# Expert dispatch scatter: completion semaphores and the number of indirect DMAs in flight

A Trainium2 kernel in raw Bass, reviewed for correctness before it was run.

## The reference

~~~python
import numpy as np
import jax
import jax.numpy as jnp
def _softmax(x, axis=-1):
    return jax.nn.softmax(x, axis=axis)
def _gelu(x):
    return jax.nn.gelu(x, approximate=True)
def _silu(x):
    return jax.nn.silu(x)
def _sigmoid(x):
    return jax.nn.sigmoid(x)
def _layernorm(x, axis=-1, eps=1e-05):
    m = jnp.mean(x, axis=axis, keepdims=True)
    v = jnp.var(x, axis=axis, keepdims=True)
    return (x - m) / jnp.sqrt(v + eps)
def _scatter_add(tgt, idx, src, axis=0):
    return tgt.at[idx].add(src)
def _segment_sum(src, seg, n):
    return jax.ops.segment_sum(src, seg, n)
kernel_name = 'mk_decoder_preln_d1_seqx_r4_f0cea7'
def setup_inputs(seed: int=0):
    np.random.seed(seed)
    _w = jnp.asarray
    def _rec_inputs():
        import jax
        import jax.numpy as jnp
        _rk = jax.random.key(seed)
        x = -0.000125 + 0.9999 * jax.random.normal(jax.random.fold_in(_rk, 1), (4, 1024, 256), jnp.float32)
        _lenS = 1024 - jax.random.randint(jax.random.fold_in(_rk, 7), (4,), 0, max(1, 1024 // 4) + 1, jnp.int32)
        _lenS2 = 77 - jax.random.randint(jax.random.fold_in(_rk, 8), (4,), 0, max(1, 77 // 4) + 1, jnp.int32)
        _ctx_768P = jax.random.normal(jax.random.fold_in(_rk, 11), (4, 16, 192), jnp.float32)
        _ctx_768c = jax.random.dirichlet(jax.random.fold_in(_rk, 511), 0.3 * jnp.ones((16,), jnp.float32), (4, 77))
        _ctx_768t = jnp.einsum('bsk,bkd->bsd', _ctx_768c, _ctx_768P)
        _ctx_768t = _ctx_768t * jax.lax.rsqrt(jnp.mean(jnp.square(_ctx_768t)) + 1e-12) * 0.953939
        ctx_768 = 0.00272024 + 0.999456 * (_ctx_768t + 0.3 * jax.random.normal(jax.random.fold_in(_rk, 611), (4, 77, 192), jnp.float32))
        return (x, ctx_768)
    x, ctx_768 = _rec_inputs()
    def _L0_attn_setup():
        import jax, jax.numpy as jnp
        import numpy as np
        B, T, D_MODEL = (2, 128, 256)
        D_INNER, D_HEAD, D_CONV = (512, 64, 4)
        N_HEADS, D_STATE = (32, 32)
        DT_MIN, DT_MAX, K_MAX, EPS = (0.0001, 0.1, 0.5, 1e-08)
        def _forward(x, W_in, dw_weight, dw_bias, W_bc, W_out, skip, A_log, dt_bias):
            Bsz, Tlen, D = x.shape
            DI, K = dw_weight.shape
            H, N = A_log.shape
            DH = DI // H
            proj = jnp.einsum('btd,od->bto', x, W_in)
            gate = proj[..., :DI]
            value_raw = proj[..., DI:2 * DI]
            params = proj[..., 2 * DI:].reshape(Bsz, Tlen, H, 2)
            xp = jnp.pad(value_raw, ((0, 0), (K - 1, 0), (0, 0)))
            conv = dw_bias + sum((xp[:, k:k + Tlen, :] * dw_weight[:, k] for k in range(K)))
            value = jax.nn.silu(conv)
            dt = jnp.clip(jax.nn.softplus(params[..., 0] + dt_bias), DT_MIN, DT_MAX)
            kd = K_MAX * jax.nn.sigmoid(params[..., 1])
            A = jnp.exp(A_log)
            bc = jnp.einsum('bti,oi->bto', value, W_bc).reshape(Bsz, Tlen, H, 4, N)
            bc = bc / (jnp.sqrt(jnp.sum(bc * bc, axis=-1, keepdims=True)) + EPS)
            Bz, Bx, Cz, Cx = (bc[..., 0, :], bc[..., 1, :], bc[..., 2, :], bc[..., 3, :])
            u = value.reshape(Bsz, Tlen, H, DH)
            def step(carry, inp):
                z, s = carry
                u_t, dt_t, k_t, Bz_t, Bx_t, Cz_t, Cx_t = inp
                dtE = dt_t[:, :, None, None]
                S = 1.0 / (1.0 + dt_t[..., None] * k_t[..., None] + (dt_t * dt_t)[..., None] * A)
                z = S[..., None] * (z - dtE * A[None, :, :, None] * s + dtE * (Bz_t[..., None] * u_t[:, :, None, :]))
                s = s + dtE * z + dtE * (Bx_t[..., None] * u_t[:, :, None, :])
                y = jnp.einsum('bhn,bhnd->bhd', Cz_t, z) + jnp.einsum('bhn,bhnd->bhd', Cx_t, s)
                return ((z, s), y)
            tm = lambda a: jnp.moveaxis(a, 1, 0)
            init = (jnp.zeros((Bsz, H, N, DH), x.dtype), jnp.zeros((Bsz, H, N, DH), x.dtype))
            _, ys = jax.lax.scan(step, init, (tm(u), tm(dt), tm(kd), tm(Bz), tm(Bx), tm(Cz), tm(Cx)))
            y = jnp.moveaxis(ys, 0, 1).reshape(Bsz, Tlen, DI)
            y = (y + skip * value) * jax.nn.silu(gate)
            return jnp.einsum('bti,oi->bto', y, W_out)
        key = jax.random.key(seed)
        ks = jax.random.split(key, 8)
        n = lambda k, sh, s=1.0: jax.random.normal(k, sh, jnp.float32) * s
        return {'x': n(ks[0], (B, T, D_MODEL)), 'W_in': n(ks[1], (2 * D_INNER + N_HEADS * 2, D_MODEL), D_MODEL ** (-0.5)), 'dw_weight': n(ks[2], (D_INNER, D_CONV), D_CONV ** (-0.5)), 'dw_bias': n(ks[3], (D_INNER,), 0.1), 'W_bc': n(ks[4], (N_HEADS * 4 * D_STATE, D_INNER), D_INNER ** (-0.5)), 'W_out': n(ks[5], (D_MODEL, D_INNER), D_INNER ** (-0.5)), 'skip': jnp.ones((D_INNER,), jnp.float32), 'A_log': n(ks[6], (N_HEADS, D_STATE), 0.5), 'dt_bias': n(ks[7], (N_HEADS,), 0.5)}
    _L0_attn_all = _L0_attn_setup()
    _L0_attn_in = {k: v for k, v in _L0_attn_all.items() if k in ('W_in', 'dw_weight', 'dw_bias', 'W_bc', 'W_out', 'skip', 'A_log', 'dt_bias')}
    del _L0_attn_all
    def _L0_xattn_setup():
        import jax, jax.numpy as jnp
        import numpy as np
        N_HEADS = 16
        DIM_EMBED = 256
        DIM_CROSS = 192
        DIM_HEAD = DIM_EMBED // N_HEADS
        key = jax.random.key(seed)
        ks = jax.random.split(key, 10)
        B, Sq, Sk = (8, 1024, 77)
        s_e = 1.0 / np.sqrt(DIM_EMBED)
        s_c = 1.0 / np.sqrt(DIM_CROSS)
        return {'x': jax.random.normal(ks[0], (B, Sq, DIM_EMBED), jnp.float32), 'y': jax.random.normal(ks[1], (B, Sk, DIM_CROSS), jnp.float32), 'wq': jax.random.normal(ks[2], (DIM_EMBED, DIM_EMBED), jnp.float32) * s_e, 'bq': jax.random.normal(ks[3], (DIM_EMBED,), jnp.float32) * 0.01, 'wk': jax.random.normal(ks[4], (DIM_CROSS, DIM_EMBED), jnp.float32) * s_c, 'bk': jax.random.normal(ks[5], (DIM_EMBED,), jnp.float32) * 0.01, 'wv': jax.random.normal(ks[6], (DIM_CROSS, DIM_EMBED), jnp.float32) * s_c, 'bv': jax.random.normal(ks[7], (DIM_EMBED,), jnp.float32) * 0.01, 'wo': jax.random.normal(ks[8], (DIM_EMBED, DIM_EMBED), jnp.float32) * s_e, 'bo': jax.random.normal(ks[9], (DIM_EMBED,), jnp.float32) * 0.01}
    _L0_xattn_all = _L0_xattn_setup()
    _L0_xattn_in = {k: v for k, v in _L0_xattn_all.items() if k in ('wq', 'bq', 'wk', 'bk', 'wv', 'bv', 'wo', 'bo')}
    del _L0_xattn_all
    def _L0_ffn_setup():
        import jax, jax.numpy as jnp
        import numpy as np
        D_MODEL = 256
        D_FF = 1024
        NUM_M = 2
        E_ROUTER = 8 * NUM_M - 1
        D_FF_R = D_FF // NUM_M
        TOP_K = NUM_M * 2 - 1
        B, T = (2, 512)
        def _expert_stack(x, W1, b1, W2, b2):
            h = jax.nn.gelu(jnp.einsum('btd,edf->ebtf', x, W1) + b1[:, None, None, :], approximate=False)
            return jnp.einsum('ebtf,efd->ebtd', h, W2) + b2[:, None, None, :]
        key = jax.random.key(seed)
        ks = jax.random.split(key, 12)
        s = lambda fan_in: 1.0 / np.sqrt(fan_in)
        x = jax.random.normal(ks[0], (B, T, D_MODEL), dtype=jnp.float32)
        sW1 = jax.random.uniform(ks[1], (1, D_MODEL, D_FF), jnp.float32, -s(D_MODEL), s(D_MODEL))
        sb1 = jax.random.uniform(ks[2], (1, D_FF), jnp.float32, -s(D_MODEL), s(D_MODEL))
        sW2 = jax.random.uniform(ks[3], (1, D_FF, D_MODEL), jnp.float32, -s(D_FF), s(D_FF))
        sb2 = jax.random.uniform(ks[4], (1, D_MODEL), jnp.float32, -s(D_FF), s(D_FF))
        rW1 = jax.random.uniform(ks[5], (E_ROUTER, D_MODEL, D_FF_R), jnp.float32, -s(D_MODEL), s(D_MODEL))
        rb1 = jax.random.uniform(ks[6], (E_ROUTER, D_FF_R), jnp.float32, -s(D_MODEL), s(D_MODEL))
        rW2 = jax.random.uniform(ks[7], (E_ROUTER, D_FF_R, D_MODEL), jnp.float32, -s(D_FF_R), s(D_FF_R))
        rb2 = jax.random.uniform(ks[8], (E_ROUTER, D_MODEL), jnp.float32, -s(D_FF_R), s(D_FF_R))
        gW = jax.random.uniform(ks[9], (D_MODEL, E_ROUTER), jnp.float32, -s(D_MODEL), s(D_MODEL))
        gb = jax.random.uniform(ks[10], (E_ROUTER,), jnp.float32, -s(D_MODEL), s(D_MODEL))
        return {'x': x, 'sW1': sW1, 'sb1': sb1, 'sW2': sW2, 'sb2': sb2, 'rW1': rW1, 'rb1': rb1, 'rW2': rW2, 'rb2': rb2, 'gW': gW, 'gb': gb}
    _L0_ffn_all = _L0_ffn_setup()
    _L0_ffn_in = {k: v for k, v in _L0_ffn_all.items() if k in ('sW1', 'sb1', 'sW2', 'sb2', 'rW1', 'rb1', 'rW2', 'rb2', 'gW', 'gb')}
    del _L0_ffn_all
    return {'x': x, 'ctx_768': ctx_768, 'L0_attn_W_in': _L0_attn_in['W_in'], 'L0_attn_dw_weight': _L0_attn_in['dw_weight'], 'L0_attn_dw_bias': _L0_attn_in['dw_bias'], 'L0_attn_W_bc': _L0_attn_in['W_bc'], 'L0_attn_W_out': _L0_attn_in['W_out'], 'L0_attn_skip': _L0_attn_in['skip'], 'L0_attn_A_log': _L0_attn_in['A_log'], 'L0_attn_dt_bias': _L0_attn_in['dt_bias'], 'L0_xattn_wq': _L0_xattn_in['wq'], 'L0_xattn_bq': _L0_xattn_in['bq'], 'L0_xattn_wk': _L0_xattn_in['wk'], 'L0_xattn_bk': _L0_xattn_in['bk'], 'L0_xattn_wv': _L0_xattn_in['wv'], 'L0_xattn_bv': _L0_xattn_in['bv'], 'L0_xattn_wo': _L0_xattn_in['wo'], 'L0_xattn_bo': _L0_xattn_in['bo'], 'L0_ffn_sW1': _L0_ffn_in['sW1'], 'L0_ffn_sb1': _L0_ffn_in['sb1'], 'L0_ffn_sW2': _L0_ffn_in['sW2'], 'L0_ffn_sb2': _L0_ffn_in['sb2'], 'L0_ffn_rW1': _L0_ffn_in['rW1'], 'L0_ffn_rb1': _L0_ffn_in['rb1'], 'L0_ffn_rW2': _L0_ffn_in['rW2'], 'L0_ffn_rb2': _L0_ffn_in['rb2'], 'L0_ffn_gW': _L0_ffn_in['gW'], 'L0_ffn_gb': _L0_ffn_in['gb']}
def reference(x, ctx_768, L0_attn_W_in, L0_attn_dw_weight, L0_attn_dw_bias, L0_attn_W_bc, L0_attn_W_out, L0_attn_skip, L0_attn_A_log, L0_attn_dt_bias, L0_xattn_wq, L0_xattn_bq, L0_xattn_wk, L0_xattn_bk, L0_xattn_wv, L0_xattn_bv, L0_xattn_wo, L0_xattn_bo, L0_ffn_sW1, L0_ffn_sb1, L0_ffn_sW2, L0_ffn_sb2, L0_ffn_rW1, L0_ffn_rb1, L0_ffn_rW2, L0_ffn_rb2, L0_ffn_gW, L0_ffn_gb):
    import jax
    import jax.numpy as jnp
    def _L0_attn_ref(x, W_in, dw_weight, dw_bias, W_bc, W_out, skip, A_log, dt_bias):
        import jax, jax.numpy as jnp
        import numpy as np
        B, T, D_MODEL = (2, 128, 256)
        D_INNER, D_HEAD, D_CONV = (512, 64, 4)
        N_HEADS, D_STATE = (32, 32)
        DT_MIN, DT_MAX, K_MAX, EPS = (0.0001, 0.1, 0.5, 1e-08)
        def _forward(x, W_in, dw_weight, dw_bias, W_bc, W_out, skip, A_log, dt_bias):
            Bsz, Tlen, D = x.shape
            DI, K = dw_weight.shape
            H, N = A_log.shape
            DH = DI // H
            proj = jnp.einsum('btd,od->bto', x, W_in)
            gate = proj[..., :DI]
            value_raw = proj[..., DI:2 * DI]
            params = proj[..., 2 * DI:].reshape(Bsz, Tlen, H, 2)
            xp = jnp.pad(value_raw, ((0, 0), (K - 1, 0), (0, 0)))
            conv = dw_bias + sum((xp[:, k:k + Tlen, :] * dw_weight[:, k] for k in range(K)))
            value = jax.nn.silu(conv)
            dt = jnp.clip(jax.nn.softplus(params[..., 0] + dt_bias), DT_MIN, DT_MAX)
            kd = K_MAX * jax.nn.sigmoid(params[..., 1])
            A = jnp.exp(A_log)
            bc = jnp.einsum('bti,oi->bto', value, W_bc).reshape(Bsz, Tlen, H, 4, N)
            bc = bc / (jnp.sqrt(jnp.sum(bc * bc, axis=-1, keepdims=True)) + EPS)
            Bz, Bx, Cz, Cx = (bc[..., 0, :], bc[..., 1, :], bc[..., 2, :], bc[..., 3, :])
            u = value.reshape(Bsz, Tlen, H, DH)
            def step(carry, inp):
                z, s = carry
                u_t, dt_t, k_t, Bz_t, Bx_t, Cz_t, Cx_t = inp
                dtE = dt_t[:, :, None, None]
                S = 1.0 / (1.0 + dt_t[..., None] * k_t[..., None] + (dt_t * dt_t)[..., None] * A)
                z = S[..., None] * (z - dtE * A[None, :, :, None] * s + dtE * (Bz_t[..., None] * u_t[:, :, None, :]))
                s = s + dtE * z + dtE * (Bx_t[..., None] * u_t[:, :, None, :])
                y = jnp.einsum('bhn,bhnd->bhd', Cz_t, z) + jnp.einsum('bhn,bhnd->bhd', Cx_t, s)
                return ((z, s), y)
            tm = lambda a: jnp.moveaxis(a, 1, 0)
            init = (jnp.zeros((Bsz, H, N, DH), x.dtype), jnp.zeros((Bsz, H, N, DH), x.dtype))
            _, ys = jax.lax.scan(step, init, (tm(u), tm(dt), tm(kd), tm(Bz), tm(Bx), tm(Cz), tm(Cx)))
            y = jnp.moveaxis(ys, 0, 1).reshape(Bsz, Tlen, DI)
            y = (y + skip * value) * jax.nn.silu(gate)
            return jnp.einsum('bti,oi->bto', y, W_out)
        return _forward(x, W_in, dw_weight, dw_bias, W_bc, W_out, skip, A_log, dt_bias)
    def _L0_xattn_ref(x, y, wq, bq, wk, bk, wv, bv, wo, bo):
        import jax, jax.numpy as jnp
        import numpy as np
        N_HEADS = 16
        DIM_EMBED = 256
        DIM_CROSS = 192
        DIM_HEAD = DIM_EMBED // N_HEADS
        B, Sq, E = x.shape
        H, D = (N_HEADS, DIM_HEAD)
        q = (x @ wq + bq).reshape(B, Sq, H, D).transpose(0, 2, 1, 3)
        k = (y @ wk + bk).reshape(B, -1, H, D).transpose(0, 2, 1, 3)
        v = (y @ wv + bv).reshape(B, -1, H, D).transpose(0, 2, 1, 3)
        scores = jnp.einsum('bhqd,bhkd->bhqk', q, k) / jnp.sqrt(jnp.asarray(D, x.dtype))
        attn = jax.nn.softmax(scores, axis=-1)
        out = jnp.einsum('bhqk,bhkd->bhqd', attn, v)
        out = out.transpose(0, 2, 1, 3).reshape(B, Sq, E)
        return out @ wo + bo
    def _L0_ffn_ref(x, sW1, sb1, sW2, sb2, rW1, rb1, rW2, rb2, gW, gb):
        import jax, jax.numpy as jnp
        import numpy as np
        D_MODEL = 256
        D_FF = 1024
        NUM_M = 2
        E_ROUTER = 8 * NUM_M - 1
        D_FF_R = D_FF // NUM_M
        TOP_K = NUM_M * 2 - 1
        B, T = (2, 512)
        def _expert_stack(x, W1, b1, W2, b2):
            h = jax.nn.gelu(jnp.einsum('btd,edf->ebtf', x, W1) + b1[:, None, None, :], approximate=False)
            return jnp.einsum('ebtf,efd->ebtd', h, W2) + b2[:, None, None, :]
        shared_enc = _expert_stack(x, sW1, sb1, sW2, sb2).sum(0)
        weights = jax.nn.softmax(x @ gW + gb, axis=-1)
        topv, topi = jax.lax.top_k(weights, TOP_K)
        gated = (jax.nn.one_hot(topi, E_ROUTER, dtype=weights.dtype) * topv[..., None]).sum(axis=-2)
        router_out = _expert_stack(x, rW1, rb1, rW2, rb2)
        router_enc = jnp.einsum('ebtd,bte->btd', router_out, gated)
        return shared_enc + router_enc + x
    x = x + _L0_attn_ref(_layernorm(x, axis=-1), L0_attn_W_in, L0_attn_dw_weight, L0_attn_dw_bias, L0_attn_W_bc, L0_attn_W_out, L0_attn_skip, L0_attn_A_log, L0_attn_dt_bias)
    x = x + _L0_xattn_ref(_layernorm(x, axis=-1), ctx_768, L0_xattn_wq, L0_xattn_bq, L0_xattn_wk, L0_xattn_bk, L0_xattn_wv, L0_xattn_bv, L0_xattn_wo, L0_xattn_bo)
    x = x + _L0_ffn_ref(_layernorm(x, axis=-1), L0_ffn_sW1, L0_ffn_sb1, L0_ffn_sW2, L0_ffn_sb2, L0_ffn_rW1, L0_ffn_rb1, L0_ffn_rW2, L0_ffn_rb2, L0_ffn_gW, L0_ffn_gb)
    return x
_drawn_inputs = setup_inputs
def setup_inputs(seed=0):
    import zlib
    import numpy as np
    out = dict(_drawn_inputs(seed))
    spreads = {'L0_attn_skip': (1.0, 0.2)}
    factors = {'L0_attn_dt_bias': 8.0,
     'L0_xattn_bq': 8.0,
     'L0_xattn_bk': 8.0,
     'L0_xattn_bv': 7.001,
     'L0_xattn_bo': 6.605,
     'L0_ffn_sb1': 8.0,
     'L0_ffn_sb2': 7.063,
     'L0_ffn_rW1': 2.923,
     'L0_ffn_rb1': 8.0,
     'L0_ffn_rW2': 2.766,
     'L0_ffn_rb2': 8.0,
     'L0_ffn_gW': 3.006,
     'L0_ffn_gb': 8.0}
    for name, (base, spread) in spreads.items():
        noise = np.random.default_rng([zlib.crc32(name.encode()), seed]).standard_normal(out[name].shape)
        drawn = base * np.exp(spread * noise) if base else spread * noise
        out[name] = jnp.asarray(drawn.astype(out[name].dtype))
    for name, factor in factors.items():
        out[name] = (out[name] * factor).astype(out[name].dtype)
    return out
~~~

## The kernel before

This version passed the check below.

Parts that the change does not touch are left out, as marked.

~~~python
from contextlib import ExitStack
import numpy as np
import concourse.bass as bass
from concourse import mybir
F32 = mybir.dt.float32
I32 = mybir.dt.int32
ALU = mybir.AluOpType
ACT = mybir.ActivationFunctionType
AX = mybir.AxisListType
P = 128
B, T, DM = 4, 1024, 256
NTOK = B * T
DI, H, N, DH = 512, 32, 32, 16
KCONV = 4
L = 64
CH = 4
UT = CH * L
NU = NTOK // UT
TT = UT // P
NT = NTOK // P
UPB = T // UT
G, J = 8, 4
LANES = G * CH
EPS_LN, EPS_BC = 1e-5, 1e-8
SMALLEST = 1e-30
DT_MIN, DT_MAX, Y_MAX = 1e-4, 0.1, 0.106
# ... lines 27 to 31 left out
def constants():
# ... lines 33 to 42 left out
    c["pick"] = np.tile(((np.arange(P) % 32)[:, None, None] == np.arange(4)[None, :, None]).astype(np.float32),
                        (1, 1, SK))
    c["onesz"] = np.tile((np.arange(32)[None] // DQ == np.arange(2)[:, None]).astype(np.float32)[None], (SK, 1, 1))
    c["allones"] = np.ones((P, P), np.float32)
    c["before"] = (np.arange(P)[:, None] < np.arange(P)[None]).astype(np.float32)
    c["thr"] = np.tile(np.arange(NTOK // RT, dtype=np.float32)[None] * RT, (P, 1))
# ... lines 49 to 52 left out
PT = 512
NPASS = NTOK // PT
PA = PT // P
PBANKS = 5
PAD = (KCONV - 1) * B
# ... lines 58 to 68 left out
PRING = projection_order()
PIDX = {k: i for i, k in enumerate(PRING)}
def projections(nc, d, x, st, wbc):
    with ExitStack() as ctx:
        def sb(name, shape, dt=F32):
            return ctx.enter_context(nc.sbuf_tensor("p_" + name, shape, dt))
        def ps(name, shape):
            return ctx.enter_context(nc.psum_tensor("pp_" + name, shape, F32))
        def sem(name):
            return ctx.enter_context(nc.semaphore("p_" + name))
# ... lines 79 to 87 left out
        rstd = sb("rstd", [P, NPASS, PA])
        xn = sb("xn", [P, 2, PA, DM])
        xnt = sb("xnt", [P, 2, 2, PT])
        vraw = sb("vraw", [P, 2, 4, PT + PAD])
# ... lines 92 to 98 left out
        NW = 4
# ... lines 100 to 165 left out
        def _(pe):
# ... lines 167 to 182 left out
            def normed_turned(u):
                pe.wait_ge(xn_ready, u + 1)
                for k in range(2):
                    o = put(("xT", u, k))
                    for a in range(PA):
                        mm = pe.transpose(o[:, a * P:(a + 1) * P], xn[:, u % 2, a, k * P:(k + 1) * P], ident[:])
                    mm.then_inc(ring_full, 1)
            def values(u):
# ... lines 191 to 286 left out
        def _(dve):
            V = nc.vector
# ... lines 289 to 308 left out
            def normed(u):
                if u >= 2:
                    dve.wait_ge(xnt_ready, 2 * (u - 1))
                for a in range(PA):
                    ins = V.tensor_scalar(xn[:, u % 2, a, :], xt[:, u, a, :], mv[:, u, a, 0:1], rstd[:, u, a:a + 1],
                                          ALU.subtract, ALU.mult)
                ins.then_inc(xn_ready, 1)
# ... lines 316 to 340 left out
GP = G // 2
UQ = NU // B
SLIDE = 25
TC = UT // 4
def mixer(nc, d, st, wbc, x, x1, x_out, ahead):
    with ExitStack() as ctx:
        def sb(name, shape, dt=F32):
            return ctx.enter_context(nc.sbuf_tensor(name, shape, dt))
        def ps(name, shape):
            return ctx.enter_context(nc.psum_tensor(name, shape, F32))
        def sem(name):
            return ctx.enter_context(nc.semaphore(name))
# ... lines 353 to 396 left out
        NW = 7
# ... lines 398 to 795 left out
        def _(dve):
            V = nc.vector
# ... lines 798 to 812 left out
            def spread(v):
                return v.unsqueeze(len(v.shape)).broadcast_to([*v.shape, DH])
            V.memset(pq[:], 1.0)
            V.memset(hc[:], 0.0)
# ... lines 817 to 1068 left out
def attention(nc, d, x, x1, wbc, x_out, ahead):
    st = {k: nc.dram_tensor(k + "_scratch", shape, dt).ap() for k, shape, dt in (
# ... lines 1071 to 1074 left out
SK, DC = 77, 192
DQ = DM // 16
XU = 512
XNU = NTOK // XU
XA = XU // P
XF = 3
class CrossOperands:
    def __init__(self, wbc, loaded):
# ... lines 1083 to 1087 left out
        def part(rows, *shape):
            n = int(np.prod(shape))
            v = self.spare[0:rows, taken[0]:taken[0] + n]
            taken[0] += n
            if len(shape) == 1:
                return v
            names = "abc"[:len(shape)]
            return v.rearrange(f"p ({' '.join(names)}) -> p {' '.join(names)}", **dict(zip(names, shape)))
        self.ident = part(P, P)
# ... lines 1097 to 1130 left out
XRING = cross_ring()
XIDX = {k: i for i, k in enumerate(XRING)}
def cross_attention(nc, x1, mv2, x_out, ahead):
    with ExitStack() as ctx:
        def sb(name, shape):
            return ctx.enter_context(nc.sbuf_tensor("x_" + name, shape, F32))
        def ps(name, shape):
            return ctx.enter_context(nc.psum_tensor("xp_" + name, shape, F32))
        def sem(name):
            return ctx.enter_context(nc.semaphore("x_" + name))
# ... lines 1141 to 1151 left out
        rstd = sb("rstd", [P, NT])
        xn = sb("xn", [P, XA, DM])
        xnt = sb("xnt", [P, 2, XU])
        qt = sb("qt", [P, 2, 2, XU])
# ... lines 1156 to 1165 left out
        NW = 20
# ... lines 1167 to 1203 left out
        def _(pe):
# ... lines 1205 to 1212 left out
            def normed_turned(u, k):
                pe.wait_ge(xn_ready, u + 1)
                o = put(("xT", u, k))
                for a in range(XA):
                    mm = pe.transpose(o[:, a * P:(a + 1) * P], xn[:, a, k * P:(k + 1) * P], ident[:])
                mm.then_inc(ring_full, 1)
            def queries(u, m):
# ... lines 1220 to 1318 left out
                valued(u, 2)
                valued(u, 3)
            for i in range(2):
                outputs(XNU - 1, i)
        @block.scalar
        def _(act):
            act.wait_ge(w_loaded, 16 * NW)
            act.wait_ge(set_ready, 2)
            def take(key):
                i = XIDX[key]
                act.wait_ge(ring_full, i + 1)
                return ring[:, i % 2, :]
            def roots(n0, n1, count):
                act.wait_ge(stat_ready, count)
                nc.scalar.activation(std[:, n0:n1], mv[:, n0:n1, 1], ACT.Sqrt, bias=epsln[:, 0:1]) \
                    .then_inc(std_ready, 1)
            def normed_turned(u, k):
                o = take(("xT", u, k))
                nc.scalar.copy(xnt[:, k, :], o).then_inc(xnt_ready, 1)
            def queries(u, m):
                o = take(("q", u, m))
                nc.scalar.activation(qt[:, u % 2, m, :], o, ACT.Identity, bias=bq[:, m:m + 1]).then_inc(qt_ready, 1)
            roots(0, XA, 1)
            for m in range(2):
                o = take(("kT", m))
                nc.scalar.activation(kraw[:, m].rearrange("p b s -> p (b s)"), o[:, 0:B * SK], ACT.Identity,
                                     bias=bk[:, m:m + 1]).then_inc(kraw_ready, 1)
            act.wait_ge(vz_zero, 1)
            for i in range(2):
                o = take(("v", i))
                for a in range(2):
                    v = o[0:SK, a * DM:(a + 1) * DM].rearrange("p (h q e) -> p h q e", q=2, e=DQ)
                    for q in range(2):
                        nc.scalar.copy(vz[:, 2 * i + a, q::2, q * DQ:(q + 1) * DQ], v[:, :, q, :]) \
                            .then_inc(vz_ready, 1)
            for k in range(2):
                normed_turned(0, k)
            for m in range(2):
                queries(0, m)
            roots(XA, XF * XA, 2)
            for u in range(XNU):
                if u == 1:
                    roots(XF * XA, NT, 3)
                if u + 1 < XNU:
                    for k in range(2):
                        normed_turned(u + 1, k)
                    for m in range(2):
                        queries(u + 1, m)
                o = take(("mT", u))
                nc.scalar.mul(mt[:], o, -1.0).then_inc(mt_ready, 1)
                for k in range(4):
                    act.wait_ge(st_full, 4 * u + k + 1)
                    if 4 * u + k >= 2:
                        act.wait_ge(o_done, 4 * u + k - 1)
                    for r in range(4):
                        nc.scalar.activation(pt[:, k % 2, r, :], sc[0:SK, r, :], ACT.Exp, scale=DQ ** -0.5) \
                            .then_inc(pt_ready, 1)
        @block.vector
        def _(dve):
            V = nc.vector
            chain = [0]
            def link(ins):
                chain[0] += 1
                ins.then_inc(chain_ready, 1)
                dve.wait_ge(chain_ready, chain[0])
            V.memset(epsln[:], EPS_LN).then_inc(set_ready, 1)
            V.memset(cb[DC - P:], 1.0).then_inc(set_ready, 1)
            V.memset(vz[:], 0.0).then_inc(vz_zero, 1)
            def stats(n0, n1):
                for n in range(n0, n1):
                    if n == 0:
                        dve.wait_ge(w_loaded, 16 * NW)
                    if n == XA:
                        dve.wait_ge(x_next, 16)
                    if n == XF * XA:
                        dve.wait_ge(x_in, 48)
                    ins = V.bn_stats(bst[:, n, :], xres[:, n, :])
                link(ins)
                for n in range(n0, n1):
                    ins = V.bn_aggr(mv[:, n, :], bst[:, n, :])
                ins.then_inc(stat_ready, 1)
            def roots(n0, n1, count):
                dve.wait_ge(std_ready, count)
                link(V.reciprocal(rstd[:, n0:n1], std[:, n0:n1]))
            def normed(u):
                if u > 0:
                    dve.wait_ge(ring_full, XIDX[("xT", u - 1, 1)] + 1)
                for a in range(XA):
                    n = XA * u + a
                    ins = V.tensor_scalar(xn[:, a, :], xres[:, n, :], mv[:, n, 0:1], rstd[:, n:n + 1],
                                          ALU.subtract, ALU.mult)
                ins.then_inc(xn_ready, 1)
                dve.wait_ge(xn_ready, u + 1)
                xr = xres[:, XA * u:XA * u + XA, :]
                link(V.tensor_tensor(xr, xr, bob[:].unsqueeze(1).broadcast_to([P, XA, DM]), ALU.add))
            def largest(u, a):
                dve.wait_ge(s_full, 4 * u + a + 1)
                if a == 0 and u > 0:
                    dve.wait_ge(ring_full, XIDX[("mT", u - 1)] + 1)
                V.tensor_reduce(mx[:, a, :, 0:4], sc[:, :, 0:4 * SK].rearrange("p r (q k) -> p r q k", q=4),
                                AX.X, ALU.max).then_inc(mx_ready, 1)
            def divided(u, m):
                dve.wait_ge(o_done, 4 * u + 2 * m + 2)
                link(V.reciprocal(rec[:], sump[:]))
                V.tensor_tensor(ot[:, u % 2, m, :], op[:], rec[:], ALU.mult).then_inc(ot_ready, 1)
            def residual(u, i):
                dve.wait_ge(ring_full, XIDX[("out", u, i)] + 1)
                n = XA * u + 2 * i
                V.tensor_tensor(xres[:, n:n + 2, :], ring[:, XIDX[("out", u, i)] % 2, :]
                                .rearrange("p (a m) -> p a m", a=2), xres[:, n:n + 2, :], ALU.add) \
                    .then_inc(x2_ready, 1)
            def next_stats(u, i, count):
                dve.wait_ge(x2_ready, 2 * u + i + count)
                n0, n1 = XA * u + 2 * i, XA * u + 2 * (i + count)
                for n in range(n0, n1):
                    ins = V.bn_stats(bst2[:, n, :], xres[:, n, :])
                link(ins)
                for n in range(n0, n1):
                    V.bn_aggr(mv2[:, n, :], bst2[:, n, :])
            stats(0, XA)
            V.memset(mx[:], 0.0)
            V.memset(rec[:], 0.0)
            roots(0, XA, 1)
            normed(0)
            for m in range(2):
                dve.wait_ge(kraw_ready, m + 1)
                for par in range(2):
                    V.tensor_scalar(kz[:, :, m, par, :], kraw[:, m], parity[:, par:par + 1], None, ALU.mult) \
                        .then_inc(kz_ready, 1)
            stats(XA, XF * XA)
            roots(XA, XF * XA, 2)
            normed(1)
            for u in range(XNU):
                for a in range(XA):
                    largest(u, a)
                if u > 0:
                    divided(u - 1, 1)
                if u == 0:
                    stats(XF * XA, NT)
                if u == 1:
                    roots(XF * XA, NT, 3)
                if u + 2 < XNU:
                    normed(u + 2)
                if u > 0:
                    residual(u - 1, 0)
                divided(u, 0)
                if u > 0:
                    residual(u - 1, 1)
                    next_stats(u - 1, 0, 2)
            divided(XNU - 1, 1)
            for i in range(2):
                residual(XNU - 1, i)
                next_stats(XNU - 1, i, 1)
NE, TOPK, FF = 15, 3, 512
RT = 256
NRT = (TOPK * NTOK + NE * (RT - 1)) // RT
NROW = (NRT + 2) * RT
XP = 24
XW = DM + 2
NFILL = 16
ZR = NROW // P // NFILL
NB = NTOK // 512
def experts(nc, d, xres, mv, out, xnt):
    with ExitStack() as ctx:
        def sb(name, shape, dt=F32):
            return ctx.enter_context(nc.sbuf_tensor("f_" + name, shape, dt))
        def ps(name, shape):
            return ctx.enter_context(nc.psum_tensor("fp_" + name, shape, F32))
        def sem(name):
            return ctx.enter_context(nc.semaphore("f_" + name))
        xg = nc.dram_tensor("xg_scratch", (NROW, XW), F32).ap()
        ident = sb("ident", [P, P])
        before = sb("before", [P, P])
        allones = sb("allones", [P, P])
        thr = sb("thr", [P, NTOK // RT])
        tids = sb("tids", [1, NRT + 2])
        padid = sb("padid", [P, ZR], I32)
        tokid = sb("tokid", [P, NT], I32)
        gw = sb("gw", [P, 2, 32])
        gb = sb("gb", [P, 1])
        bs1 = sb("bs1", [P, 2, 4])
        ws1 = sb("ws1", [P, 2, 2, FF])
        ws2 = sb("ws2", [P, 2, 4, DM])
        b1 = sb("b1", [P, 2, 4])
        b2 = sb("b2", [NE + 1, DM])
        w1 = sb("w1", [P, 2, 2, FF])
        w2 = sb("w2", [P, 2, 4, DM])
        epsln = sb("epsln", [P, 1])
        fill = sb("fill", [P, ZR, XW])
        std = sb("std", [P, NT])
        rstd = sb("rstd", [P, NT])
        xn = sb("xn", [P, NT, XW])
        lgt = sb("lgt", [P, 2, 512])
        lg = sb("lg", [P, NT, NE])
        mx = sb("mx", [P, NT])
        sm = sb("sm", [P, NT])
        pr = sb("pr", [P, NT, XP])
        top = sb("top", [P, NT, 8])
        rest = sb("rest", [P, NT, XP])
        mask = sb("mask", [P, NT, NE])
        gate = sb("gate", [P, NT, NE + 1])
        gnext = sb("gnext", [P, 2, 4, NE + 1])
        gt = sb("gt", [NE + 1, 2, 512])
        ct = sb("ct", [P, 2, NT, NE])
        off = sb("off", [P, NT + 1, NE])
        cmp_ = sb("cmp", [P, NE, NTOK // RT])
        incl = sb("incl", [P, NE + 1])
        ntl = sb("ntl", [P, NE])
        first = sb("first", [P, NE])
        sv = sb("sv", [P, NT, NE])
        s8 = sb("s8", [P, NT, 8])
        rowid = sb("rowid", [P, NT, TOPK], I32)
        eq = sb("eq", [P, NT, NE])
        gk = sb("gk", [P, TOPK, NT])
        tcmp = sb("tcmp", [1, NRT + 2, NE])
        tef = sb("tef", [1, NRT + 2])
        te = sb("te", [1, NRT + 2], I32)
        hT = sb("hT", [P, 2, 4, 512])
        xr = sb("xr", [P, 2, 2, XW])
        meta = sb("meta", [P, 2, 2, 2])
        xrt = sb("xrt", [P, 2, 2, RT])
        yr = sb("yr", [P, 2, 2, DM])
        hp = ps("h", [P, 4, 512])
        yp = ps("y", [P, 4, 512])
        w_loaded = sem("w_loaded")
        NW = 9
        ident_in = sem("ident_in")
        ws_in = sem("ws_in")
        eps_ready = sem("eps_ready")
        std_ready = sem("std_ready")
        fill_ready = sem("fill_ready")
        filled = sem("filled")
        xn_ready = sem("xn_ready")
        tok_ready = sem("tok_ready")
        xt_full = sem("xt_full")
        xnt_ready = sem("xnt_ready")
        lgt_full = sem("lgt_full")
        lgt_ready = sem("lgt_ready")
        lg_full = sem("lg_full")
        lg_ready = sem("lg_ready")
        cent_ready = sem("cent_ready")
        prob_ready = sem("prob_ready")
        step = sem("step")
        gate_ready = sem("gate_ready")
        cum_full = sem("cum_full")
        cum_ready = sem("cum_ready")
        te_ready = sem("te_ready")
        rowid_ready = sem("rowid_ready")
        gcol_ready = sem("gcol_ready")
        scattered = sem("scattered")
        gt_full = sem("gt_full")
        gnext_ready = sem("gnext_ready")
        gt_ready = sem("gt_ready")
        h_full = sem("h_full")
        h_ready = sem("h_ready")
        y_done = sem("y_done")
        b_done = sem("b_done")
        y_used = sem("y_used")
        acc_in = sem("acc_in")
        w_in = [sem(f"w_in{i}") for i in range(2)]
        xr_in = [sem(f"xr_in{i}") for i in range(2)]
        meta_ready = sem("meta_ready")
        xrt_full = sem("xrt_full")
        xrt_ready = sem("xrt_ready")
        hr_full = sem("hr_full")
        hr_ready = sem("hr_ready")
        yr_full = sem("yr_full")
        yr_ready = sem("yr_ready")
        yr_out = [sem(f"yr_out{i}") for i in range(2)]
        xgv = xg.rearrange("(t a p) m -> t p a m", a=2, p=P)
        accv = out.rearrange("(n p) m -> p n m", p=P)
        fv = xg.rearrange("(q p a) m -> q p (a m)", q=NFILL, p=P)
        block = ctx.enter_context(nc.Block())
        @block.sync
        def _(sp):
            sp.dma_start(ident[:], d["ident"]).then_inc(ident_in, 16)
            for dst, src in ((gw[:], d["gW"].rearrange("(k p) e -> p k e", p=P)), (gb[:], d["gb"]),
                             (before[:], d["before"]), (allones[:], d["allones"]), (thr[:], d["thr"]),
                             (tids[:], d["tids"]), (b2[:], d["b2"]), (padid[:], d["padid"]), (tokid[:], d["tokid"])):
                sp.dma_start(dst, src).then_inc(w_loaded, 16)
            for e in range(2):
                sp.dma_start(ws1[:, e], d["W1"][NE + e].rearrange("(k p) f -> p k f", p=P)).then_inc(ws_in, 16)
                sp.dma_start(ws2[:, e], d["W2"][NE + e].rearrange("(k p) f -> p k f", p=P)).then_inc(ws_in, 16)
                sp.dma_start(bs1[:, e], d["b1"][NE + e]).then_inc(ws_in, 16)
            sp.wait_ge(fill_ready, 1)
            for q in range(NFILL):
                sp.dma_start(fv[q], fill[:].rearrange("p a m -> p (a m)")).then_inc(filled, 16)
            def load_weights(t, par):
                e = sp.value_load(te[0:1, bass.ds(t, 1)], min_val=0, max_val=NE - 1)
                sp.dma_start(w1[:, par], d["W1"][bass.ds(e, 1)].rearrange("a (k p) f -> p (a k) f", p=P)) \
                    .then_inc(w_in[par], 16)
                sp.dma_start(w2[:, par], d["W2"][bass.ds(e, 1)].rearrange("a (k p) f -> p (a k) f", p=P)) \
                    .then_inc(w_in[par], 16)
                sp.dma_start(b1[:, par], d["b1"][bass.ds(e, 1)].rearrange("a p f -> p (a f)")).then_inc(w_in[par], 16)
            def load_rows(t, par):
                sp.dma_start(xr[:, par], xgv[t]).then_inc(xr_in[par], 16)
            sp.wait_ge(te_ready, 1)
            for par in range(2):
                load_weights(par, par)
            sp.wait_ge(scattered, 16 * NT * TOPK)
            for par in range(2):
                load_rows(par, par)
            for n, nb in enumerate([*range(2, NB), 0, 1]):
                sp.wait_ge(y_used, n + 3)
                sp.dma_start(accv[:, 4 * nb:4 * nb + 4, :], xres[:, 4 * nb:4 * nb + 4, :]).then_inc(acc_in, 16)
            with sp.Fori(0, NRT // 2) as i:
                for par in range(2):
                    t = 2 * i + par
                    sp.wait_ge(xrt_full, t + 1)
                    sp.wait_ge(meta_ready, t + 1)
                    load_rows(t + 2, par)
                    sp.wait_ge(yr_full, t + 3)
                    load_weights(t + 2, par)
            for par in range(2):
                sp.wait_ge(yr_out[par], 32 * (NRT // 2))
            for par in range(2):
                sp.wait_ge(xr_in[par], 16 * (NRT // 2) + 16)
                sp.wait_ge(w_in[par], 48 * (NRT // 2) + 48)
        @block.gpsimd
        def _(pool):
            pool.wait_ge(filled, 16 * NFILL)
            pool.wait_ge(xn_ready, NT)
            pool.wait_ge(tok_ready, 1)
            pool.wait_ge(rowid_ready, 1)
            for k in range(TOPK):
                if k > 0:
                    pool.wait_ge(scattered, 16 * NT * k)
                nc.gpsimd.tensor_copy(xn[:, :, DM + 1], gk[:, k, :]).then_inc(gcol_ready, 1)
                pool.wait_ge(gcol_ready, k + 1)
                for n in range(NT):
                    pool.indirect_dma_start(xg, bass.IndirectOffsetOnAxis(ap=rowid[:, n, k:k + 1], axis=0),
                                            xn[:, n, :], None).then_inc(scattered, 16)
            pool.wait_ge(acc_in, 16 * NB)
            for t in range(NRT):
                par = t % 2
                pool.wait_ge(yr_ready, t * 2 + 6)
                if t > 0:
                    pool.wait_ge(yr_out[1 - par], 32 * ((t + 1) // 2))
                for a in range(2):
                    pool.indirect_dma_start(
                        out, bass.IndirectOffsetOnAxis(ap=meta[:, par, a, 0:1].bitcast(I32), axis=0),
                        yr[:, par, a, :], None, bounds_check=NTOK - 1, oob_is_err=False,
                        compute_op=ALU.add).then_inc(yr_out[par], 16)
        @block.tensor
        def _(pe):
            pe.wait_ge(ident_in, 16)
            for i in range(NT):
                pe.wait_ge(xn_ready, i + 1)
                if i >= 2:
                    pe.wait_ge(xnt_ready, i - 1)
                for k in range(2):
                    mm = pe.transpose(hp[:, i % 2, k * P:(k + 1) * P], xn[:, i, k * P:(k + 1) * P], ident[:])
                mm.then_inc(xt_full, 1)
            pe.wait_ge(w_loaded, 16 * NW)
            for r in range(2):
                pe.wait_ge(xnt_ready, NT // 2 * (r + 1))
                for k in range(2):
                    for c in range(4):
                        t0 = (4 * r + c) * 512
                        mm = pe.matmul(yp[32 * c:32 * c + 32, 2 + r, :], gw[:, k, :], xnt[:, k, t0:t0 + 512],
                                       start=(k == 0), stop=(k == 1))
                mm.then_inc(lgt_full, 1)
            pe.wait_ge(ws_in, 96)
            def hidden(e, nb):
                s = 2 * nb + e
                for f in range(4):
                    if s > 0:
                        pe.wait_ge(h_ready, 4 * (s - 1) + f + 1)
                    for k in range(2):
                        mm = pe.matmul(hp[:, f, :], ws1[:, e, k, f * P:(f + 1) * P],
                                       xnt[:, k, nb * 512:(nb + 1) * 512], start=(k == 0), stop=(k == 1))
                    mm.then_inc(h_full, 1)
            def outputs(e, nb):
                pe.wait_ge(h_ready, 4 * (2 * nb + e) + 4)
                if e == 0 and nb >= 2:
                    pe.wait_ge(y_used, nb - 1)
                for a in range(4):
                    for f in range(4):
                        mm = pe.matmul(yp[:, 2 * (nb % 2) + a // 2, (a % 2) * DM:(a % 2 + 1) * DM],
                                       hT[:, e, f, a * P:(a + 1) * P], ws2[:, e, f, :],
                                       start=(e == 0 and f == 0 and a % 2 == 0), stop=(e == 1 and f == 3),
                                       skip_group_check=True)
                mm.then_inc(y_done, 1)
            def gates_turned(n, nb, bank):
                for a in range(4):
                    mm = pe.transpose(hp[0:NE + 1, bank, a * P:(a + 1) * P], gate[:, 4 * nb + a, :], ident[:])
                mm.then_inc(gt_full, 1)
            def gate_bias(n, nb, alone):
                pe.wait_ge(gt_ready, n + 1)
                for a in range(4):
                    mm = pe.matmul(yp[:, 2 * (nb % 2) + a // 2, (a % 2) * DM:(a % 2 + 1) * DM],
                                   gt[:, n % 2, a * P:(a + 1) * P], b2[:],
                                   start=(alone and a % 2 == 0), stop=True, skip_group_check=True)
                mm.then_inc(b_done, 1)
            hidden(0, 0)
            for r in range(2):
                pe.wait_ge(lgt_ready, r + 1)
                for a in range(4):
                    mm = pe.transpose(yp[:, r, a * P:(a + 1) * P], lgt[:, r, a * P:(a + 1) * P], ident[:])
                mm.then_inc(lg_full, 1)
            hidden(1, 0)
            pe.wait_ge(lg_ready, 2)
            outputs(0, 0)
            hidden(0, 1)
            outputs(1, 0)
            pe.wait_ge(gate_ready, 1)
            pe.wait_ge(h_ready, 12)
            flat = mask[:].rearrange("p n e -> p (n e)")
            pe.matmul(hp[:, 2, 0:NT * NE], before[:], flat, start=True, stop=True)
            pe.matmul(hp[:, 3, 0:NT * NE], allones[:], flat, start=True, stop=True).then_inc(cum_full, 1)
            pe.wait_ge(cum_ready, 2)
            hidden(1, 1)
            outputs(0, 1)
            def block_of_tokens(nb, bank, early):
                def tokens(k):
                    return xnt[:, k, bass.ds(nb * 512, 512)]
                def hidden_here(e):
                    for f in range(4):
                        if e == 1:
                            pe.wait_ge(h_ready, nb * 8 + (f + 1))
                        elif f == 3:
                            pe.wait_ge(gt_ready, nb - 1)
                        for k in range(2):
                            mm = pe.matmul(hp[:, f, :], ws1[:, e, k, f * P:(f + 1) * P], tokens(k),
                                           start=(k == 0), stop=(k == 1))
                        mm.then_inc(h_full, 1)
                def outputs_to(e, half):
                    for a in range(4):
                        for f in range(4):
                            mm = pe.matmul(yp[:, 2 * half + a // 2, (a % 2) * DM:(a % 2 + 1) * DM],
                                           hT[:, e, f, a * P:(a + 1) * P], ws2[:, e, f, :],
                                           start=(e == 0 and f == 0 and a % 2 == 0), stop=(e == 1 and f == 3),
                                           skip_group_check=True)
                    mm.then_inc(y_done, 1)
                pe.wait_ge(h_ready, nb * 8)
                pe.wait_ge(gnext_ready, nb - 1)
                for a in range(4):
                    mm = pe.transpose(hp[0:NE + 1, 3, a * P:(a + 1) * P], gnext[:, bank, a, :], ident[:])
                mm.then_inc(gt_full, 1)
                hidden_here(0)
                outputs_to(1, 1 - bank)
                if not early:
                    pe.wait_ge(gt_ready, nb - 2)
                    for a in range(4):
                        mm = pe.matmul(yp[:, 2 * (1 - bank) + a // 2, (a % 2) * DM:(a % 2 + 1) * DM],
                                       gt[:, 1 - bank, a * P:(a + 1) * P], b2[:], start=False, stop=True,
                                       skip_group_check=True)
                    mm.then_inc(b_done, 1)
                hidden_here(1)
                pe.wait_ge(h_ready, nb * 8 + 4)
                pe.wait_ge(y_used, nb - 1)
                outputs_to(0, bank)
            block_of_tokens(2, 0, True)
            block_of_tokens(3, 1, False)
            with pe.Fori(0, NB // 2 - 2) as i:
                block_of_tokens(2 * i + 4, 0, False)
                block_of_tokens(2 * i + 5, 1, False)
            pe.wait_ge(h_ready, 8 * NB)
            outputs(1, NB - 1)
            gate_bias(NB - 3, NB - 1, False)
            for nb in range(2):
                gates_turned(NB - 2 + nb, nb, nb)
            for nb in range(2):
                pe.wait_ge(y_used, NB - 1 + nb)
                gate_bias(NB - 2 + nb, nb, True)
            pe.wait_ge(y_used, NB + 2)
            pe.sem_inc(yr_full, 2)
            def turn(par):
                for k in range(2):
                    for a in range(2):
                        mm = pe.transpose(yp[:, 2 + par, k * RT + a * P:k * RT + (a + 1) * P],
                                          xr[:, par, a, k * P:(k + 1) * P], ident[:])
                mm.then_inc(xrt_full, 1)
            pe.wait_ge(xr_in[0], 16)
            turn(0)
            with pe.Fori(0, NRT // 2) as i:
                for par in range(2):
                    t = 2 * i + par
                    pe.wait_ge(xrt_ready, t + 1)
                    pe.wait_ge(w_in[par], i * 48 + 48)
                    for f in range(4):
                        pe.wait_ge(hr_ready, t * 4 + f + 1)
                        for k in range(2):
                            mm = pe.matmul(hp[:, f, 0:RT], w1[:, par, k, f * P:(f + 1) * P], xrt[:, par, k, :],
                                           start=(k == 0), stop=(k == 1))
                        mm.then_inc(hr_full, 1)
                    pe.wait_ge(xr_in[1 - par], i * 16 + (par * 16 + 16))
                    turn(1 - par)
                    pe.wait_ge(yr_ready, t * 2 + 2)
                    pe.wait_ge(hr_ready, t * 4 + 8)
                    for a in range(2):
                        for f in range(4):
# ... lines 1811 to 1882 left out
        def _(dve):
            V = nc.vector
# ... lines 1885 to 1896 left out
            for i in range(NT):
                V.tensor_scalar(xn[:, i, 0:DM], xres[:, i, :], mv[:, i, 0:1], rstd[:, i:i + 1],
                                ALU.subtract, ALU.mult).then_inc(xn_ready, 1)
            link(V.memset(fill[:], 0.0))
            dve.wait_ge(w_loaded, 16 * NW)
            V.tensor_copy(fill[:, :, DM].bitcast(I32), padid[:]).then_inc(fill_ready, 1)
            V.tensor_copy(xn[:, :, DM].bitcast(I32), tokid[:]).then_inc(tok_ready, 1)
            dve.wait_ge(xn_ready, NT)
            for i in range(0, NT, 4):
                ins = V.tensor_tensor(xres[:, i:i + 4, :], xres[:, i:i + 4, :], xn[:, i:i + 4, 0:DM], ALU.add)
            link(ins)
            dve.wait_ge(lg_ready, 2)
# ... lines 1909 to 1923 left out
            link(ins)
            link(V.memset(top[:, :, TOPK:8], -1.0))
            for i in range(NT):
                ins = V.match_replace(rest[:, i, :], top[:, i, :], pr[:, i, :], -1.0)
# ... lines 1928 to 1951 left out
            link(ins)
            for k in range(TOPK):
                link(V.tensor_tensor(eq[:], sv[:], per(s8[:, :, k], NE), ALU.is_equal))
                link(V.tensor_tensor(eq[:], eq[:], gate[:, :, 0:NE], ALU.mult))
                link(V.tensor_reduce(gk[:, k, :], eq[:], AX.X, ALU.add))
            V.tensor_scalar(rowid[:], s8[:, :, 0:TOPK], 1.0, None, ALU.subtract).then_inc(rowid_ready, 1)
            dve.wait_ge(y_done, 4)
            accumulate(1)
# ... lines 1960 to 1982 left out
def program(nc, d, out):
    x1 = nc.dram_tensor("x1_scratch", (NTOK, DM), F32).ap()
    with nc.sbuf_tensor("wbc", [P, 4, G, 4, P], F32) as wbc, nc.semaphore("x1_out") as x_out, \
            nc.semaphore("cross_loaded") as loaded:
        ahead = CrossOperands(wbc, loaded)
        attention(nc, d, d["x"].rearrange("b t m -> (b t) m"), x1, wbc, x_out, ahead)
        with nc.sbuf_tensor("mv2", [P, NT, 2], F32) as mv2:
            cross_attention(nc, x1, mv2, x_out, ahead)
            experts(nc, d, ahead.xres, mv2, out, ahead.spare.rearrange("p (k t) -> p k t", k=2))
def layouts(inputs):
# ... lines 1993 to 2007 left out
    r["dt_bias_b"] = np.tile(np.asarray(inputs["L0_attn_dt_bias"])[rows], B)[:, None]
# ... lines 2009 to 2012 left out
    r["bo"] = np.tile(np.asarray(inputs["L0_xattn_bo"])[None], (P, 1))
# ... lines 2014 to 2026 left out
def kernel(**inputs):
# ... lines 2028 to 2033 left out
    for name, a in layouts(inputs).items():
        arrays[f"in_{name}_dram"] = a
        args[name] = nc.dram_tensor(f"in_{name}_dram", a.shape, _mybir.dt.from_np(a.dtype), kind="ExternalInput").ap()
    out = nc.dram_tensor("out_0_dram", (B, T, DM), F32, kind="ExternalOutput").ap()
# ... lines 2038 to 2041 left out
~~~

## The change

The expert stage scatters each normalised token row, with its token id and gate, into `xg` by 96 indirect DMAs issued from GpSimd: 32 token tiles for each of three choices. This version keeps at most `FLIGHT = 3` of them outstanding. It replaces the single completion semaphore by a rotating set of three, and each new scatter first waits for the previous scatter that used its semaphore. The pass boundaries and the row loads on the sync queue wait for the full count of every semaphore in the set.

~~~diff
--- before.py
+++ after.py
@@ -1475,8 +1475,9 @@
 NROW = (NRT + 2) * RT
 XP = 24
 XW = DM + 2
 NFILL = 16
+FLIGHT = 3
 ZR = NROW // P // NFILL
 NB = NTOK // 512
 def experts(nc, d, xres, mv, out, xnt):
     with ExitStack() as ctx:
@@ -1564,9 +1565,9 @@
         cum_ready = sem("cum_ready")
         te_ready = sem("te_ready")
         rowid_ready = sem("rowid_ready")
         gcol_ready = sem("gcol_ready")
-        scattered = sem("scattered")
+        scattered = [sem(f"scattered{i}") for i in range(FLIGHT)]
         gt_full = sem("gt_full")
         gnext_ready = sem("gnext_ready")
         gt_ready = sem("gt_ready")
         h_full = sem("h_full")
@@ -1614,9 +1615,10 @@
                 sp.dma_start(xr[:, par], xgv[t]).then_inc(xr_in[par], 16)
             sp.wait_ge(te_ready, 1)
             for par in range(2):
                 load_weights(par, par)
-            sp.wait_ge(scattered, 16 * NT * TOPK)
+            for i in range(FLIGHT):
+                sp.wait_ge(scattered[i], 16 * len(range(i, NT * TOPK, FLIGHT)))
             for par in range(2):
                 load_rows(par, par)
             for n, nb in enumerate([*range(2, NB), 0, 1]):
                 sp.wait_ge(y_used, n + 3)
@@ -1641,14 +1643,18 @@
             pool.wait_ge(tok_ready, 1)
             pool.wait_ge(rowid_ready, 1)
             for k in range(TOPK):
                 if k > 0:
-                    pool.wait_ge(scattered, 16 * NT * k)
+                    for i in range(FLIGHT):
+                        pool.wait_ge(scattered[i], 16 * len(range(i, NT * k, FLIGHT)))
                 nc.gpsimd.tensor_copy(xn[:, :, DM + 1], gk[:, k, :]).then_inc(gcol_ready, 1)
                 pool.wait_ge(gcol_ready, k + 1)
                 for n in range(NT):
+                    m = NT * k + n
+                    if m >= FLIGHT:
+                        pool.wait_ge(scattered[m % FLIGHT], 16 * (m // FLIGHT))
                     pool.indirect_dma_start(xg, bass.IndirectOffsetOnAxis(ap=rowid[:, n, k:k + 1], axis=0),
-                                            xn[:, n, :], None).then_inc(scattered, 16)
+                                            xn[:, n, :], None).then_inc(scattered[m % FLIGHT], 16)
             pool.wait_ge(acc_in, 16 * NB)
             for t in range(NRT):
                 par = t % 2
                 pool.wait_ge(yr_ready, t * 2 + 6)
~~~

## The check

The check is the build for the chip, then a run in the instruction-level simulator with its race detector on. The run must end, and the outputs must be finite and agree with the reference within bounds. The ways it can end:

A. it passes
B. a data race: two accesses to the same memory (SBUF, PSUM or DRAM) that nothing orders, a PSUM bank conflict among them
C. a semaphore race: a wait that different increments can meet, or an increment or clear that is not ordered with a wait and can change what the wait sees
D. deadlock or hang: instructions wait on each other for ever, whether the build finds the cycle, the simulator stops, or the run times out
E. NaN or inf turns up in an output or on the way
F. wrong values: finite, but they differ from the reference by more than the check allows
G. a read of memory that was never written or still holds another tile's data, or an access out of bounds
H. the build refuses the kernel: no space, an operand or instruction that the hardware rules do not allow, or a check of the builder such as low-precision accumulation
I. the chip stops the program with an error

## The review, before the run

The edit replaces `scattered` by three semaphores and adds throttling waits on GpSimd. Data, shapes, offsets and dtypes of the scatters are untouched.

**Counts per slot.** DMA number `m = NT * k + n` runs from 0 to 95 and increments `scattered[m % FLIGHT]` by 16. Its slot has seen exactly `m // 3` earlier DMAs, and the wait is `16 * (m // FLIGHT)`. So m=3 waits for 16 on slot 0, m=32 for 160 on slot 2, m=33 for 176 on slot 0 and m=95 for 496 on slot 2. The guard `m >= FLIGHT` skips only the three waits for zero. No wait asks for an increment that is not yet issued.

**Pass boundaries.** Before the column `xn[:, :, DM + 1]` is overwritten, every scatter of the earlier passes must have finished reading it.
- For k=1, `len(range(i, 32, 3))` gives 11, 11 and 10, which sum to 32.
- For k=2, `len(range(i, 64, 3))` gives 22, 21 and 21, which sum to 64.

Each value equals all increments issued on that slot so far, so the three waits together cover every reader. The copy then signals `gcol_ready`, and `pool.wait_ge(gcol_ready, k + 1)` orders it before the new scatters.

**Rows read back.** SP waits for `len(range(i, 96, 3))` = 32 on each slot, or 512 on all three, before `load_rows`. That is every scatter, so both early `load_rows` and those in the loop are ordered after all writes of `xg`.

**Semaphore race.** On one slot only one DMA is in flight, because Pool waits for the previous one before it issues the next. A threshold of 16·j can therefore be met only by the first j DMAs. This is the one-semaphore-per-in-flight-slot rule of the Trainium skill's "DMA: Bandwidth & Descriptors". SP's 512 is the final total of a counter that only rises. No clear is added.

**Deadlock.** The new Pool waits depend only on DMAs that Pool has already issued. Those DMAs depend on `filled`, `xn_ready`, `tok_ready`, `rowid_ready` and `gcol_ready`, none of which needs SP past its scatter wait. Pool reaches `acc_in` only after its last scatter is issued. SP issues the `acc_in` stores after the scatters finish. The order is as before, only later in time.

**DRAM overlap between scatters.** The earlier version allowed 32 at once on `xg` and passed. This version orders more of them and removes no ordering. The fill still precedes them through `pool.wait_ge(filled, 16 * NFILL)`.

**Resources.** There are two more semaphores, about 50 in this stage against the 256 on the core, of which some are reserved. The names `f_scattered0..2` are distinct, and the list is built like `w_in`. No SBUF or PSUM is added.

**Python scope.** `i` in the SP body is rebound later by `sp.Fori`, after the wait loop is done. `m` is local to the Pool body. All shown uses of the old scalar semaphore are converted; a leftover use in an omitted line would break the build, but the change list implies none.

**Numerics.** Each row is written with the same source and the same row id, so the values do not depend on the throttle.

The place that deserves the least trust is the boundary wait before `nc.gpsimd.tensor_copy`. The slot phase shifts there, since 32 is not a multiple of 3, and a uniform count would be wrong. The `len(range(...))` form gives the uneven counts correctly.

Chances: A 95%, B 1%, C 1%, D 1%, E 0.3%, F 0.5%, G 0.3%, H 0.7%, I 0.2%.

Forecast: A

## The result

The version passed the check.

## An earlier try

An earlier version of this change failed with a semaphore race:

~~~text
SemaphoreRace: Pool (I-36155) waits for semaphore $217 f_scattered >= 16, which can be met by Pool (I-36146) (incremented it to 16) and also by Pool (I-36152) (incremented it to 48): on hardware the wait may pass after either.
~~~

From that version to this one:

~~~diff
--- before.py
+++ after.py
@@ -1560,19 +1560,19 @@
         cent_ready = sem("cent_ready")
         prob_ready = sem("prob_ready")
         step = sem("step")
         gate_ready = sem("gate_ready")
         cum_full = sem("cum_full")
         cum_ready = sem("cum_ready")
         te_ready = sem("te_ready")
         rowid_ready = sem("rowid_ready")
         gcol_ready = sem("gcol_ready")
-        scattered = sem("scattered")
+        scattered = [sem(f"scattered{i}") for i in range(FLIGHT)]
         gt_full = sem("gt_full")
         gnext_ready = sem("gnext_ready")
         gt_ready = sem("gt_ready")
         h_full = sem("h_full")
         h_ready = sem("h_ready")
         y_done = sem("y_done")
         b_done = sem("b_done")
         y_used = sem("y_used")
         acc_in = sem("acc_in")
@@ -1610,19 +1610,20 @@
                     .then_inc(w_in[par], 16)
                 sp.dma_start(w2[:, par], d["W2"][bass.ds(e, 1)].rearrange("a (k p) f -> p (a k) f", p=P)) \
                     .then_inc(w_in[par], 16)
                 sp.dma_start(b1[:, par], d["b1"][bass.ds(e, 1)].rearrange("a p f -> p (a f)")).then_inc(w_in[par], 16)
             def load_rows(t, par):
                 sp.dma_start(xr[:, par], xgv[t]).then_inc(xr_in[par], 16)
             sp.wait_ge(te_ready, 1)
             for par in range(2):
                 load_weights(par, par)
-            sp.wait_ge(scattered, 16 * NT * TOPK)
+            for i in range(FLIGHT):
+                sp.wait_ge(scattered[i], 16 * len(range(i, NT * TOPK, FLIGHT)))
             for par in range(2):
                 load_rows(par, par)
             for n, nb in enumerate([*range(2, NB), 0, 1]):
                 sp.wait_ge(y_used, n + 3)
                 sp.dma_start(accv[:, 4 * nb:4 * nb + 4, :], xres[:, 4 * nb:4 * nb + 4, :]).then_inc(acc_in, 16)
             with sp.Fori(0, NRT // 2) as i:
                 for par in range(2):
                     t = 2 * i + par
                     sp.wait_ge(xrt_full, t + 1)
@@ -1637,27 +1638,28 @@
                 sp.wait_ge(w_in[par], 48 * (NRT // 2) + 48)
         @block.gpsimd
         def _(pool):
             pool.wait_ge(filled, 16 * NFILL)
             pool.wait_ge(xn_ready, NT)
             pool.wait_ge(tok_ready, 1)
             pool.wait_ge(rowid_ready, 1)
             for k in range(TOPK):
                 if k > 0:
-                    pool.wait_ge(scattered, 16 * NT * k)
+                    for i in range(FLIGHT):
+                        pool.wait_ge(scattered[i], 16 * len(range(i, NT * k, FLIGHT)))
                 nc.gpsimd.tensor_copy(xn[:, :, DM + 1], gk[:, k, :]).then_inc(gcol_ready, 1)
                 pool.wait_ge(gcol_ready, k + 1)
                 for n in range(NT):
                     m = NT * k + n
                     if m >= FLIGHT:
-                        pool.wait_ge(scattered, 16 * (m - FLIGHT + 1))
+                        pool.wait_ge(scattered[m % FLIGHT], 16 * (m // FLIGHT))
                     pool.indirect_dma_start(xg, bass.IndirectOffsetOnAxis(ap=rowid[:, n, k:k + 1], axis=0),
-                                            xn[:, n, :], None).then_inc(scattered, 16)
+                                            xn[:, n, :], None).then_inc(scattered[m % FLIGHT], 16)
             pool.wait_ge(acc_in, 16 * NB)
             for t in range(NRT):
                 par = t % 2
                 pool.wait_ge(yr_ready, t * 2 + 6)
                 if t > 0:
                     pool.wait_ge(yr_out[1 - par], 32 * ((t + 1) // 2))
                 for a in range(2):
                     pool.indirect_dma_start(
                         out, bass.IndirectOffsetOnAxis(ap=meta[:, par, a, 0:1].bitcast(I32), axis=0),
~~~

## Why

**The throttle wait inside the scatter loop.** This is the place that an earlier try decides. That try kept one semaphore and waited with `pool.wait_ge(scattered, 16 * (m - FLIGHT + 1))`. Only m = 3 gives a threshold of 16, and the tool refused exactly a Pool wait of `f_scattered >= 16`.

At m = 3 the scatters m = 0, 1 and 2 were all issued and nothing ordered their completions. The first completion brought the counter to 16 and another brought it to 48, and either could satisfy the wait. Whether the wait is read as "scatter 0 has finished" or as "one scatter has finished", the count could say only "some increments have arrived".

The version under review waits with `pool.wait_ge(scattered[m % FLIGHT], 16 * (m // FLIGHT))`. Among the earlier scatters, m shares a slot only with m − 3, m − 6 and so on, and Pool waits for m − 3 before it issues m. The threshold 16·(m // 3) is the full total of all increments issued on that slot so far, so no later DMA can help to reach it.

The two versions differ only in the semaphore layout and its thresholds. One failed and the other passed, which ties the cause to the layout and thresholds together.

**Why one semaphore was enough before the change.** The original had up to 32 scatters in flight on one counter and passed. Its Pool waits were for 512 and 1024, and the SP wait was for 1536. Each was the whole sum issued on the counter at that point in Pool's order, or the final sum. Sharing was harmless because no wait asked for a value part of the way.

**The pass boundary.** `nc.gpsimd.tensor_copy(xn[:, :, DM + 1], gk[:, k, :])` rewrites a column that earlier scatters read. The waits of `16 * len(range(i, NT * k, FLIGHT))` are 176, 176 and 160 for k = 1, and 352, 336 and 336 for k = 2. Each is the full total on its slot.

A rounded count of `16 * (NT * k // FLIGHT)` would give 160 on all three slots at k = 1. Scatters 30 and 31 could then still be reading the column when the copy overwrites it (not run).

**A threshold one step too high.** With `16 * (m // FLIGHT + 1)`, Pool at m = 3 would wait for 32 on slot 0. Only scatter 0 has been issued there, and the scatter that would add the rest stands after the wait in Pool's own code. Pool would wait for ever (not run).

**Rows read back.** SP waits for 512 on each of the three slots before the first `load_rows`. That is 32 scatters per slot and 96 in all, so every write of `xg` precedes the first read.

**No cycle between Pool and SP.** SP issues the fill DMAs before its scatter wait, and Pool waits for `filled` before its first scatter. Pool's wait on `acc_in` stands after its last scatter, and SP's `acc_in` stores stand after its scatter waits. SP thus waits for scatters that Pool issues without needing anything later from SP.

**Not settled.** The runs do not show whether a limit of three helps, since the unthrottled version passed as well. The earlier try reports one wait, and nothing is shown about its later ones.

## On a chip

The simulator pass does not show how the 96 indirect DMAs behave on a device, or what the limit of three costs in time. The Trainium skill's "Debugging Trainium Hangs" names too many descriptors for the SBUF carveout on the Pool queue as a cause of hangs; whether fewer scatters outstanding ease that is not shown, and no chip run is shown for either version.

## The review in hindsight

The forecast was right. The deciding step was "On one slot only one DMA is in flight, because Pool waits for the previous one before it issues the next." That property is exactly what the earlier try lacked, and its absence is what the tool reported there. The review backed it with thresholds for m = 3, 32, 33 and 95, and it also worked out the uneven boundary counts 11, 11 and 10.

It placed least trust in the boundary wait. The uneven counts justify care there, but the try that failed was stopped at the throttle wait inside the loop, for m = 3. The review closed that place too, so the ranking cost nothing.

## What to carry to other kernels

When a change limits how many DMAs are in flight, look at every wait that becomes a wait for part of what has been issued. On one counter shared by several DMAs in flight with nothing to order them, a threshold below the total issued so far can be met by the wrong completion, as the earlier try showed. Check that each in-flight slot has its own semaphore and that the slot's previous DMA is waited for before the next is issued, and recount the full-drain waits per slot, because the slots get uneven shares when the depth does not divide the number of transfers.
